# A change to a kernel

A Trainium2 kernel in raw Bass. Each change is traced through the code before it is run; then its result is given, and at the end why.

## The inputs

From the reference program:

~~~python
kernel_name = 'mk_sandwich_d1_jaxref_r8_bd52fb'
_drawn_inputs = setup_inputs
def setup_inputs(seed: int=0):
    np.random.seed(seed)
    _w = jnp.asarray
    def _L0_attn_setup():
        import jax, jax.numpy as jnp
        import numpy as np
        B, S, E, H = (2, 256, 256, 16)
        NOPE, ROPE, VD = (128, 64, 128)
        QH = NOPE + ROPE
        LORA = 64
        ROPE_THETA = 10000.0
        EPS = 1e-06
        def _rope(xp, cos, sin):
            d2 = xp.shape[-1] // 2
            x1, x2 = (xp[..., :d2], xp[..., d2:])
            return jnp.concatenate([x1 * cos - x2 * sin, x2 * cos + x1 * sin], axis=-1)
        key = jax.random.key(seed)
        ks = jax.random.split(key, 5)
        sd = lambda n: 1.0 / np.sqrt(n)
        return {'x': jax.random.normal(ks[0], (B, S, E), jnp.float32), 'wq': jax.random.normal(ks[1], (E, H * QH), jnp.float32) * sd(E), 'wkv_a': jax.random.normal(ks[2], (E, LORA + ROPE), jnp.float32) * sd(E), 'wkv_b': jax.random.normal(ks[3], (LORA, H * (NOPE + VD)), jnp.float32) * sd(LORA), 'wo': jax.random.normal(ks[4], (H * VD, E), jnp.float32) * sd(H * VD), 'kv_norm_scale': jnp.ones((LORA,), jnp.float32)}
    _L0_attn_in = _L0_attn_setup()
    def _L0_ffn_setup():
        import jax, jax.numpy as jnp
        import numpy as np
        B, S, H = (1, 128, 256)
        F = 128
        E = 16
        K = 2
        NS = 1
        ROUTE_SCALE = 1.0
        key = jax.random.key(seed)
        ks = jax.random.split(key, 8)
        def w(k, shape, fan_in):
            return jax.random.normal(k, shape, jnp.float32) * fan_in ** (-0.5)
        return {'hidden_states': jax.random.normal(ks[0], (B, S, H), jnp.float32), 'gate_w': w(ks[1], (H, E), H), 'expert_bias': jnp.zeros((E,), jnp.float32), 'shared_gate_w': w(ks[2], (H, F * NS), H), 'shared_up_w': w(ks[3], (H, F * NS), H), 'shared_down_w': w(ks[4], (F * NS, H), F * NS), 'experts_gate_up': w(ks[5], (E, H, 2 * F), H), 'experts_down': w(ks[6], (E, F, H), F)}
    _L0_ffn_in = _L0_ffn_setup()
    _d = {'L0_attn_x': _L0_attn_in['x'], 'L0_attn_wq': _L0_attn_in['wq'], 'L0_attn_wkv_a': _L0_attn_in['wkv_a'], 'L0_attn_wkv_b': _L0_attn_in['wkv_b'], 'L0_attn_wo': _L0_attn_in['wo'], 'L0_attn_kv_norm_scale': _L0_attn_in['kv_norm_scale'], 'L0_ffn_gate_w': _L0_ffn_in['gate_w'], 'L0_ffn_expert_bias': _L0_ffn_in['expert_bias'], 'L0_ffn_shared_gate_w': _L0_ffn_in['shared_gate_w'], 'L0_ffn_shared_up_w': _L0_ffn_in['shared_up_w'], 'L0_ffn_shared_down_w': _L0_ffn_in['shared_down_w'], 'L0_ffn_experts_gate_up': _L0_ffn_in['experts_gate_up'], 'L0_ffn_experts_down': _L0_ffn_in['experts_down']}
    _x0 = _d['L0_attn_x']
    _d['L0_attn_x'] = jax.random.normal(jax.random.fold_in(jax.random.key(seed), 1), (1, 2048, 256), dtype=_x0.dtype)
    del _x0
    return _d
def setup_inputs(seed=0):
    import zlib
    import numpy as np
    out = dict(_drawn_inputs(seed))
    spreads = {'L0_attn_kv_norm_scale': (1.0, 0.2), 'L0_ffn_expert_bias': (0.0, 0.1)}
    factors = {}
    for name, (base, spread) in spreads.items():
        noise = np.random.default_rng([zlib.crc32(name.encode()), seed]).standard_normal(out[name].shape)
        drawn = base * np.exp(spread * noise) if base else spread * noise
        out[name] = jnp.asarray(drawn.astype(out[name].dtype))
    for name, factor in factors.items():
        out[name] = (out[name] * factor).astype(out[name].dtype)
    return out
~~~

## The kernel

This version passes the check below. Parts that the changes do not touch are left out, as marked.

~~~python
from contextlib import ExitStack
import concourse.bass as bass
from concourse import mybir
F32 = mybir.dt.float32
F16 = mybir.dt.float16
BF16 = mybir.dt.bfloat16
U32 = mybir.dt.uint32
ALU = mybir.AluOpType
ACT = mybir.ActivationFunctionType
AX = mybir.AxisListType
P = 128
S, E = 2048, 256
NT = S // P
KE = E // P
H, NOPE, ROPE, VD, LORA = 16, 128, 64, 128, 64
QH = NOPE + ROPE
DK = LORA + ROPE
NP = H // 2
CQ = 512
NC = S // CQ
TC = CQ // P
HG = 4
QG = TC * H // HG
# ... lines 24 to 30 stand in the diff
SM_SCALE = float(QH) ** -0.5
LN_EPS, RMS_EPS = 1e-5, 1e-6
# ... lines 33 to 39 stand in the diff
C_ID, C_COS, C_SIN = 0, P, P + NT * ROPE // 2
C_SEL = C_SIN + NT * ROPE
# ... lines 42 to 47 left out
def attention_moe(nc, x, wq, wkv_a, wkv_b, wo, kv_scale, gate_w, bias, sh_gate, sh_up, sh_down,
                  ex_gu, ex_down, c32_d, c16_d, out):
    with ExitStack() as ctx:
        def sb(name, shape, dt=F32):
            return ctx.enter_context(nc.sbuf_tensor(name, shape, dt))
# ... lines 53 to 59 stand in the diff
        xnTl = sb("xnTl", [P, KE, S], F16)
        WQh = sb("WQh", [P, KE, H * DK], F16)
        WQl = sb("WQl", [P, KE, H * DK], F16)
        WO = sb("WO", [P, NP, E])
        kv = sb("kv", [P, NT, DK])
        KTh = sb("KTh", [P, S], F16)
        KTl = sb("KTl", [P, S], F16)
        WEh = sb("WEh", [P, NX, KE * 2 * F + E], F16)
# ... lines 68 to 71 left out
        mv = sb("mv", [P, NT, 2])
        var = sb("var", [P, NT])
# ... lines 74 to 81 stand in the diff
        sgb = sb("sgb", [P, TC, NE])
# ... lines 83 to 96 left out
        A = sb("A", [P, 8192])
        B = sb("B", [P, 4096])
        C = sb("C", [P, 4096])
        D = sb("D", [P, 4096])
# ... lines 101 to 103 left out
        QTh = A[:, 0:4096].bitcast(F16)
        QTl = A[:, 4096:8192].bitcast(F16)
# ... lines 106 to 112 stand in the diff
        hx = B[:, 3328:3584].rearrange("p (r f) -> p r f", r=2)
        hh = B[:, 3584:3712].bitcast(F16).rearrange("p (r c) -> p r c", r=2)
        hl = B[:, 3712:3840].bitcast(F16).rearrange("p (r c) -> p r c", r=2)
# ... lines 116 to 125 left out
        ropB = C[:, 2560:3072].rearrange("p (r h c) -> p r h c", r=2, h=HG)
# ... lines 127 to 134 stand in the diff
        kvtA = kvt[:, 0:2048].bitcast(F32).rearrange("p (t c) -> p t c", t=NT)
        kvtB = kvt[:, 2048:4096].bitcast(F32).rearrange("p (t c) -> p t c", t=NT)
        ident = c32[:, C_ID:C_ID + P]
# ... lines 138 to 155 stand in the diff
        xn_ready, xt_ready, xh_done, xl_done = map(sem, ("xn_ready", "xt_ready", "xh_done", "xl_done"))
        kva_ready, kva_done = map(sem, ("kva_ready", "kva_done"))
        kfin_ready, kt_ready, kh_done, kl_done = map(sem, ("kfin_ready", "kt_ready", "kh_done", "kl_done"))
        wt_ready, wt_done, wf_ready, wfh_done, wfl_done = map(sem, (
# ... lines 160 to 170 stand in the diff
        raw_gu_in = [sem(f"raw_gu_in_{r}") for r in range(2)]
        raw_dn_in = [sem(f"raw_dn_in_{r}") for r in range(2)]
        shared_in, raw_hi, raw_lo = map(sem, ("shared_in", "raw_hi", "raw_lo"))
        den_ready, t1_ready, on_ready, t2_ready, ont_ready, mo_ready, ysb_ready = map(sem, (
# ... lines 175 to 182 left out
        xg_in = [sem(f"xg_in_{r}") for r in range(XR)]
        res_out = [sem(f"res_out_{r}") for r in range(XR)]
        ex_ready, exh_done, exl_done, gu_ready, silu_done, h_ready, ht_ready, hh_done, hl_done, dn_done, yo_ready = map(
            sem, ("ex_ready", "exh_done", "exl_done", "gu_ready", "silu_done", "h_ready", "ht_ready", "hh_done",
                  "hl_done", "dn_done", "yo_ready"))
# ... lines 188 to 207 stand in the diff
        x1_tiles = x1_d.rearrange("(t p) e -> p t e", p=P)
# ... lines 209 to 218 left out
        def _(sp):
# ... lines 220 to 228 left out
            def load_expert(e, r):
                sp.wait_ge(raw_lo, e + 2)
                slot = 1 - r
# ... lines 232 to 234 left out
            for qc in range(NC):
                tiles = slice(qc * TC, (qc + 1) * TC)
                if qc == NC - 1:
                    sp.wait_ge(q_ready, NC * QG)
                    for k in range(KE):
                        c = k * 2 * F
                        sp.dma_start(stage[:, 0, c:c + F], sh_gate[k * P:(k + 1) * P, :]).then_inc(shared_in, 16)
                        sp.dma_start(stage[:, 0, c + F:c + 2 * F], sh_up[k * P:(k + 1) * P, :]).then_inc(shared_in, 16)
                    sp.dma_start(stage[:, 0, KE * 2 * F:], sh_down).then_inc(shared_in, 16)
# ... lines 244 to 251 stand in the diff
                sp.dma_start(x1_tiles[:, tiles, :], x1).then_inc(rows_out, 16)
            def load_own(n):
                if n >= XR:
                    sp.wait_ge(ex_ready, n - XR + 1)
                sp.dma_start(xg[:, n % XR, :], xn2_tiles[:, n, :]).then_inc(row_in[n % XR], 16)
# ... lines 257 to 274 left out
            for g in range(NC):
# ... lines 276 to 286 left out
                sp.dma_start(parts_of(g, 1), x1_tiles[:, tiles, :]).then_inc(own_in[g], 16)
            for g in range(NC):
                sp.wait_ge(out_ready, 2 * (g + 1))
                sp.dma_start(out_tiles[:, g * TC:(g + 1) * TC, :], parts_of(g, 0)).then_inc(out_done, 16)
            sp.wait_ge(out_done, 16 * NC)
# ... lines 292 to 315 stand in the diff
                for dst, src in ((slice(0, HR), slice(HR, ROPE)), (slice(HR, ROPE), slice(0, HR))):
                    sine = sinT[:, qc * TC + tile, dst].unsqueeze(1).broadcast_to([P, HG, HR])
                    ins = nc.gpsimd.tensor_tensor(ropB[:, g % 2, :, dst], pe_of(g)[:, :, src], sine, ALU.mult)
# ... lines 319 to 361 left out
        def _(act):
# ... lines 363 to 369 left out
            def copy(dst, src, scale=1.0):
                return nc.scalar.activation(dst, src, ACT.Copy, scale=scale)
# ... lines 372 to 383 left out
            for h in range(H + 1):
# ... lines 385 to 389 left out
                if h > 0:
# ... lines 391 to 399 left out
                    if KT_AFTER < g <= KT_AFTER + NT // TC:
                        b = g - KT_AFTER - 1
                        act.wait_ge(kt_ready, b + 1)
                        copy(KTh[:, b * CQ:(b + 1) * CQ], ps[:, b, :]).then_inc(kh_done, 1)
                    if g == PE_AFTER:
# ... lines 405 to 429 stand in the diff
                copy(WEh[:, 2 * p + r, :], stage[:, 1 - r, :], WS).then_inc(raw_hi, 1)
# ... lines 431 to 441 left out
            for qc in range(NC):
# ... lines 443 to 449 left out
                def q_high(tile, g):
                    n = qc * QG + tile * HG + g
                    act.wait_ge(qt_ready, n + 1)
                    dst = QTh.rearrange("p (h q) -> p h q", h=H)[:, 4 * g:4 * g + 4, bass.ds(tile * P, P)]
# ... lines 454 to 466 left out
                    act.wait_ge(rows_out, 32 * qc)
# ... lines 468 to 475 stand in the diff
                        copy(OnT[:, j % 2, 4 * b:4 * b + 4, :],
# ... lines 477 to 522 left out
            def last_norm(k, g, first, n):
# ... lines 524 to 527 left out
                for j in range(first, n):
                    t, acc = g * TC + j, parts_of(g, 0)[:, j]
# ... lines 530 to 534 left out
        def _(dve):
            steps = [0]
            def link(ins):
                steps[0] += 1
# ... lines 539 to 556 stand in the diff
            V.scalar_tensor_tensor(out=wsml[:, :, :], in0=wsm[:, :, :], scalar=WS, in1=wsmh[:, :, :],
                                   op0=ALU.mult, op1=ALU.subtract).then_inc(small_lo, 1)
            roots = [0]
            def inv_std(n, eps, scale=1.0, src=None, first=0):
# ... lines 561 to 610 left out
            for g in range(H):
# ... lines 612 to 623 left out
                if g == PE_AFTER:
                    dve.wait_ge(pe_hi, 1)
                    V.scalar_tensor_tensor(
                        out=WQl[:, :, :].rearrange("p k (h c) -> p (k h) c", c=DK)[:, :, LORA:],
                        in0=wq_raw.rearrange("p k h c -> p (k h) c")[:, :, NOPE:], scalar=WS,
# ... lines 629 to 636 stand in the diff
                if not isinstance(n, int) or n >= 2:
                    dve.wait_ge(rope_done, n - 1)
                halves = [P, HG, 2, HR]
                V.tensor_tensor(ropA[:, g % 2].rearrange("p h (x c) -> p h x c", x=2),
                                pe_of(g).rearrange("p h (x c) -> p h x c", x=2),
                                cosT[:, qc * TC + tile, :].unsqueeze(1).unsqueeze(1).broadcast_to(halves),
                                ALU.mult).then_inc(cos_done, 1)
            def q_low(qc, tile, g):
                n = qc * QG + tile * HG + g
                dve.wait_ge(qh_done, n + 1)
                dst = [t.rearrange("p (h q) -> p h q", h=H)[:, 4 * g:4 * g + 4, bass.ds(tile * P, P)]
# ... lines 648 to 709 stand in the diff
            def cut_expert(p, r):
                e = 2 * p + r
                dve.wait_ge(raw_hi, e + 2)
                V.scalar_tensor_tensor(out=WEl[:, e, :], in0=stage[:, 1 - r, :], scalar=WS, in1=WEh[:, e, :],
                                       op0=ALU.mult, op1=ALU.subtract).then_inc(raw_lo, 1)
# ... lines 715 to 796 left out
            for qc in range(NC):
                for k in range(QG + 2):
# ... lines 799 to 808 left out
                    if qc and k == 9:
# ... lines 810 to 823 stand in the diff
                                           op0=ALU.mult, op1=ALU.subtract).then_inc(raw_lo, 1)
                pair(qc, 0)
                with dve.Fori(1, NP - 1) as p:
# ... lines 827 to 845 left out
            which, col = scr[:, 1536:1536 + MT], scr[:, 1600:1600 + MT]
# ... lines 847 to 858 left out
            def list_of_tile():
                done = scr[:, 512:512 + MT * NE].rearrange("p (m e) -> p m e", e=NE)
# ... lines 861 to 961 left out
        def _(pe):
            T = nc.tensor
            def three(dst, ah, al, bh, bl, first=True, last=True):
                T.matmul(dst, ah, bh, start=first, stop=False)
                T.matmul(dst, ah, bl, start=False, stop=False)
                return T.matmul(dst, al, bh, start=False, stop=last)
# ... lines 968 to 1037 left out
            for qc in range(NC):
# ... lines 1039 to 1058 left out
                for k in range(QG + 2):
# ... lines 1060 to 1064 left out
                        turn_xn2(qc - 1)
                    if qc and k == 4:
# ... lines 1067 to 1160 stand in the diff
                    ins = T.matmul(ps[:, BK_M, 0:H * TC], selL[:, b, :], parts[:, :, :, b],
                                   start=(b == 0), stop=(b == 3))
                ins.then_inc(den_ready, 1)
                pe.wait_ge(o_free, CR_O + (qc + 1) * NP)
# ... lines 1165 to 1264 left out
def constants():
# ... lines 1266 to 1273 left out
    c[:, C_SIN:C_SEL] = np.concatenate([-sin, sin], 1).reshape(NT, P, ROPE).transpose(1, 0, 2).reshape(P, -1)
    sel = np.zeros((P, TC, P), np.float32)
    for b in range(TC):
# ... lines 1277 to 1293 stand in the diff
        'L0_ffn_shared_down_w', 'L0_ffn_experts_gate_up', 'L0_ffn_experts_down']
def kernel(**inputs):
# ... lines 1296 to 1303 left out
    for name, a in given.items():
        arrays[f"in_{name}"] = a
        args.append(nc.dram_tensor(f"in_{name}", a.shape, _mybir.dt.from_np(a.dtype), kind="ExternalInput").ap())
    args.append(nc.dram_tensor("out_0", (1, S, E), F32, kind="ExternalOutput").ap())
# ... lines 1308 to 1310 left out
~~~

## The check

Each version is built for the chip and then run in the instruction-level simulator with its race detector on. The run must end, and the outputs must be finite and agree with the reference within bounds. A version can fail by a data race, a semaphore race, a deadlock, NaN or inf, wrong values, a read of memory that it has not written, or a refusal by the build. The simulator fills memory that was never written with NaN and refuses most reads of bytes that still belong to an earlier tile.

## Change 1, to the kernel above

~~~diff
--- before.py
+++ after.py
@@ -24,7 +24,6 @@
 NE, F = 16, 128
 NX = NE + 1
 TOPK = 2
-SHIFT_FROM = 2
 MT = (TOPK * S + NE * (P - 1)) // P + 1
 GT = NT + MT
 XR = 4
@@ -33,7 +32,7 @@
 WS = 64.0
 RAW = KE * 2 * F + E
 LAG = 2
-ST_RING, MX_RING, P_RING = 4, 2, 8
+ST_RING, P_RING = 2, 4
 KT_AFTER, PE_AFTER = 7, 12
 NEG = -1e30
 OUT_PARTS = [(g, j, j + TC // 2) for g in range(NC) for j in (0, TC // 2)]
@@ -53,7 +52,7 @@
         def sem(name):
             return ctx.enter_context(nc.semaphore(name))
         c32 = sb("c32", [P, C_END])
-        c16 = sb("c16", [P, (7 + TC) * P], BF16)
+        c16 = sb("c16", [P, 7 * P], BF16)
         kvs = sb("kvs", [P, LORA])
         biasb = sb("biasb", [P, NE])
         xnTh = sb("xnTh", [P, KE, S], F16)
@@ -74,8 +73,8 @@
         std = sb("std", [P, NT])
         rstd = sb("rstd", [P, NT])
         shiftb = sb("shiftb", [P, NT])
-        mxp = sb("mxp", [P, 2, TC, NC])
-        mrow = sb("mrow", [P, 2, TC])
+        seeds = sb("seeds", [P, 32])
+        mrow = sb("mrow", [P, 2, TC], BF16)
         Lp = sb("Lp", [P, H, CQ // 32])
         rL = sb("rL", [P, H, TC])
         sig = sb("sig", [P, TC, NE])
@@ -106,7 +105,7 @@
         On = A[:, 1024:3072].rearrange("p (r c) -> p r c", r=2)
         OnT = A[:, 3072:5120].rearrange("p (r n c) -> p r n c", r=2, n=NP)
         xs = B[:, :].rearrange("p (t e) -> p t e", t=NT)
-        Pr = B[:, :].rearrange("p (r q) -> p r q", r=P_RING)
+        Pr = B[:, :].rearrange("p (r s q) -> p r s q", r=P_RING, s=2)
         xg = B[:, 0:1024].rearrange("p (r e) -> p r e", r=XR)
         yo = B[:, 1024:2048].rearrange("p (r e) -> p r e", r=XR)
         sg = B[:, 3072:3328].rearrange("p (r f) -> p r f", r=2)
@@ -127,8 +126,7 @@
         OT = C[:, :]
         wo_raw = D[:, 0:4096].rearrange("p (h e) -> p h e", h=H)
         Pacc = D[:, 0:2048].rearrange("p (r s q) -> p r s q", r=2, s=2)
-        Dm = D[:, 2048:3072].bitcast(BF16).rearrange("p (r s q) -> p r s q", r=2, s=2)
-        minus_m = D[:, 3072:4096].rearrange("p (r q) -> p r q", r=2)
+        minus_m = D[:, 2048:4096].rearrange("p (r s q) -> p r s q", r=2, s=2)
         stage = xnTl[:, :, :].rearrange("p k s -> p (k s)").bitcast(F32)[:, 0:2 * RAW].rearrange("p (r c) -> p r c", r=2)
         kvt = WEl[:, 0:6, :].rearrange("p a b -> p (a b)")
         wsm = WEl[:, 8, 0:2 * KE * (DK + NE)].bitcast(F32).rearrange("p (k c) -> p k c", k=KE)
@@ -138,18 +136,24 @@
         cosT = c32[:, C_COS:C_SIN].rearrange("p (t c) -> p t c", t=NT)
         sinT = c32[:, C_SIN:C_SEL].rearrange("p (t c) -> p t c", t=NT)
         selL = c32[:, C_SEL:C_BLK].rearrange("p (b m) -> p b m", b=TC)
-        negblk = c16[0:TC, 7 * P:11 * P].rearrange("p (j q) -> p j q", j=TC)
         iota = c32[:, C_IOTA:C_TOK]
         token = c32[:, C_TOK:C_ROW]
         row_id = c32[:, C_ROW:C_TILE]
         tile_id = c32[:, C_TILE:C_END]
-        identb, mask_qk, mask_kq, ones4, zerob, before, onesb = (c16[:, i * P:(i + 1) * P] for i in range(7))
+        identb, mask_qk, mask_kq, negident, zerob, before, onesb = (c16[:, i * P:(i + 1) * P] for i in range(7))
         xn2_d = nc.dram_tensor("xn2_rows", (S, E), F32, kind="Internal").ap()
         x1_d = nc.dram_tensor("x1_rows", (S, E), F32, kind="Internal").ap()
         res_d = nc.dram_tensor("results", (GT * P, E), F32, kind="Internal").ap()
         map_d = nc.dram_tensor("token_map", (NE * S, 1), F32, kind="Internal").ap()
         ps = ctx.enter_context(nc.psum_tensor("ps", [P, 8, 512], F32))
-        BK_O, BK_M = 6, 7
+        BK_X, BK_O, BK_M = 4, 6, 7
+        def rough(qc):
+            if qc == NC - 1:
+                pools = [w[:, :, :].rearrange("p k c -> p (k c)") for w in (WQh, WQl)]
+            else:
+                whole = WEh[:, :, :].rearrange("p a b -> p (a b)")
+                pools = [whole[:, 0:4096], whole[:, 4096:8192]]
+            return [w.bitcast(BF16).rearrange("p (r t q) -> p r t q", r=2, t=TC) for w in pools]
         in_const, in_wa, in_wq, in_wkvb, in_wo = map(sem, ("in_const", "in_wa", "in_wq", "in_wkvb", "in_wo"))
         in_x = [sem(f"in_x_{g}") for g in range(NC)]
         var_ready, std_ready = map(sem, ("var_ready", "std_ready"))
@@ -160,11 +164,10 @@
             "wt_ready", "wt_done", "wf_ready", "wfh_done", "wfl_done"))
         small_hi, small_lo, pe_hi, pe_lo = map(sem, ("small_hi", "small_lo", "pe_hi", "pe_lo"))
         dve_seq = sem("dve_seq")
-        dm_zero = sem("dm_zero")
         q_ready, q_done, cos_done, sin_done, rope_done, qt_ready, qh_done, ql_done = map(sem, (
             "q_ready", "q_done", "cos_done", "sin_done", "rope_done", "qt_ready", "qh_done", "ql_done"))
-        mx_ready, mx_free, m_ready, mt_ready, d_ready = map(sem, (
-            "mx_ready", "mx_free", "m_ready", "mt_ready", "d_ready"))
+        mx_ready, mx_out, mx_step, m_ready = map(sem, (
+            "mx_ready", "mx_out", "mx_step", "m_ready"))
         wide_ready, wide_done, shifted = map(sem, ("wide_ready", "wide_done", "shifted"))
         st_ready, exp_done, pv_done, sum_done, l_done, o_free = map(sem, (
             "st_ready", "exp_done", "pv_done", "sum_done", "l_done", "o_free"))
@@ -188,20 +191,54 @@
         own_in = [sem(f"own_in_{g}") for g in range(NC)]
         got_in = [sem(f"got_in_{k}") for k in range(len(OUT_PARTS))]
         shift_ready, normed, out_ready, out_done = map(sem, ("shift_ready", "normed", "out_ready", "out_done"))
-        CR_EXP, CR_PV, CR_SUM, CR_MX, CR_L, CR_O, CR = ST_RING, P_RING, P_RING, MX_RING, 2, 1, 2
-        def units(qc):
-            return 2 * TC * (qc + 1)
-        def spread_slots(qc):
-            return (units(qc) + 3, units(qc) + 5) if qc >= SHIFT_FROM else ()
-        def shifts(qc, p):
-            return (first_unit(qc) - first_unit(SHIFT_FROM)) // 2 + p * (units(qc) // 2)
-        def spreads(qc, p):
-            return 2 * ((qc - SHIFT_FROM) * NP + p)
+        CR_EXP, CR_PV, CR_SUM, CR_MX, CR_M, CR_L, CR_O, CR = ST_RING, P_RING, P_RING, 1, 2, 2, 1, 2
+        def tiles_of(qc):
+            return TC * (qc + 1)
+        def batch(qc, b):
+            s, r = b // (tiles_of(qc) // 2), b % (tiles_of(qc) // 2)
+            kc, i0 = r // 2, 2 * (r % 2)
+            return s, kc, i0, CQ if kc < qc else P * (i0 + 2)
+        def rough_bank(p, b):
+            return (BK_X, 0, 2)[b % 3] if isinstance(p, int) and p == 0 else BK_X
+        def folds(qc):
+            return qc + 4 if qc else 3
+        def step_incs(qc, k):
+            if qc == 0:
+                return (3, 1, 0)[k]
+            return ((1,) * (qc - 1) + (TC, 1, 1, 1, 0))[k]
+        def folds_before(qc, s, k):
+            return s * sum(step_incs(qc, i) for i in range(folds(qc))) + sum(step_incs(qc, i) for i in range(k))
+        def step_base(qc, p):
+            return sum(NP * folds_before(q, 2, 0) for q in range(qc)) + p * folds_before(qc, 2, 0)
+        def step_needs(qc, s, k):
+            last = s * (qc + 1) + (min(k + 1, qc) if qc else 0)
+            return 2 * last + 2
+        def early(qc):
+            n, every = tiles_of(qc), {0: (1, 2), 1: (2, 3), 2: (3, 4), 3: (3, 4)}[qc]
+            out, b = [], 0
+            for kt in range(n):
+                take = min(n - b, 2 if kt % every[0] == 0 else 1)
+                out.append(range(b, b + take))
+                b += take
+            return out
+        def spread_at(qc):
+            n = tiles_of(qc)
+            return (n - 3, n - 1) if qc > 1 else (n - 2, n - 1)
+        def refine_at(qc):
+            n, out, todo = tiles_of(qc), [], [(s, k) for s in range(2) for k in range(folds(qc))]
+            done = 0
+            for kt in range(n):
+                now = []
+                while todo and step_needs(qc, *todo[0]) <= done and (len(now) < 2 or kt == n - 1):
+                    now.append(todo.pop(0))
+                out.append(now)
+                done += len(early(qc)[kt])
+            return out
         HR = ROPE // 2
         def pe_of(g):
             return qs[:, g, :].rearrange("p (h c) -> p h c", c=DK)[:, :, LORA:]
-        def first_unit(qc):
-            return sum(NP * units(q) for q in range(qc))
+        def first_kt(qc):
+            return sum(NP * tiles_of(q) for q in range(qc))
         x_tiles = x.rearrange("b (t p) e -> p (b t) e", p=P)
         out_tiles = out.rearrange("b (t p) e -> p (b t) e", p=P)
         xn2_tiles = xn2_d.rearrange("(t p) e -> p t e", p=P)
@@ -244,8 +281,8 @@
                     with sp.Fori(0, NE // 2) as i:
                         for r in range(2):
                             load_expert(2 * i + r, r)
-                sp.wait_ge(pv_done, CR_PV + first_unit(qc + 1))
-                sp.wait_ge(sum_done, CR_SUM + first_unit(qc + 1))
+                sp.wait_ge(pv_done, CR_PV + first_kt(qc + 1))
+                sp.wait_ge(sum_done, CR_SUM + first_kt(qc + 1))
                 sp.dma_start(xr, x_tiles[:, tiles, :]).then_inc(xr_in, 16)
                 sp.wait_ge(xn2_ready, (qc + 1) * TC)
                 sp.dma_start(xn2_tiles[:, tiles, :], lnt).then_inc(rows_out, 16)
@@ -292,24 +329,24 @@
         @block.gpsimd
         def _(pool):
             def add_up(qc, p, half):
-                KT = TC * (qc + 1)
-                n0 = first_unit(qc) + p * units(qc)
+                KT = tiles_of(qc)
+                n0 = first_kt(qc) + p * KT
+                acc = Pacc[:, half]
                 pool.wait_ge(l_done, qc * NP + p + 1)
                 for kt in range(1, KT):
                     c0 = max(kt - TC * qc, 0) * P
-                    for s in range(2):
-                        n, i = n0 + 2 * kt + s, 2 * kt + s
-                        pool.wait_ge(exp_done, CR_EXP + n + 1)
-                        acc = Pacc[:, half, s, :]
-                        if kt == 1:
-                            ins = nc.gpsimd.tensor_tensor(acc[:, c0:], Pr[:, s, c0:], Pr[:, i, c0:], ALU.add)
-                            if c0:
-                                ins = nc.gpsimd.tensor_copy(acc[:, 0:c0], Pr[:, s, 0:c0])
-                            ins.then_inc(sum_done, 1 + 2 * s)
+                    pool.wait_ge(exp_done, CR_EXP + n0 + kt + 1)
+                    if kt == 1:
+                        ins = nc.gpsimd.tensor_tensor(acc[:, :, c0:], Pr[:, 0, :, c0:], Pr[:, 1, :, c0:], ALU.add)
+                        if c0:
+                            ins.then_inc(sum_done, 1)
+                            nc.gpsimd.tensor_copy(acc[:, :, 0:c0], Pr[:, 0, :, 0:c0]).then_inc(sum_done, 1)
                         else:
-                            pool.wait_ge(sum_done, CR_SUM + n - 1)
-                            nc.gpsimd.tensor_tensor(acc[:, c0:], acc[:, c0:], Pr[:, i % P_RING, c0:],
-                                                    ALU.add).then_inc(sum_done, 1)
+                            ins.then_inc(sum_done, 2)
+                    else:
+                        pool.wait_ge(sum_done, CR_SUM + n0 + kt)
+                        nc.gpsimd.tensor_tensor(acc[:, :, c0:], acc[:, :, c0:], Pr[:, kt % P_RING, :, c0:],
+                                                ALU.add).then_inc(sum_done, 1)
             def rotate(qc, tile, g):
                 n = qc * QG + tile * HG + g
                 pool.wait_ge(q_done, CR + n + 1)
@@ -405,25 +442,55 @@
                         act.wait_ge(in_wq, 16)
                         copy(WQh[:, :, :].rearrange("p k (h c) -> p (k h) c", c=DK)[:, :, LORA:],
                              wq_raw.rearrange("p k h c -> p (k h) c")[:, :, NOPE:], WS).then_inc(pe_hi, 1)
-            def scores_to_probs(qc, p):
-                KT = TC * (qc + 1)
-                n0 = first_unit(qc) + p * units(qc)
-                cuts = (KT, KT + 6)
-                for i in range(2 * KT):
-                    n = n0 + i
-                    c0 = max(i // 2 - TC * qc, 0) * P
-                    if i % 2 == 0 or qc < SHIFT_FROM:
-                        act.wait_ge(st_ready, n + 1)
-                    else:
-                        act.wait_ge(shifted, shifts(qc, p) + i // 2 + 1)
+            def ring_free(qc, p, g):
+                if g >= 0:
+                    act.wait_ge(mx_step, step_base(qc, p) + folds_before(qc, g // qc, g % qc + 1))
+                elif isinstance(p, int) and p == 0:
+                    act.wait_ge(mx_step, step_base(qc, 0))
+                else:
+                    g += 2 * qc
+                    act.wait_ge(mx_step, step_base(qc, p - 1) + folds_before(qc, g // qc, g % qc + 1))
+            def take_rough(qc, p, b):
+                s, kc, i0, w = batch(qc, b)
+                base, ring = rough(qc)
+                act.wait_ge(mx_ready, first_kt(qc) + p * tiles_of(qc) + b + 1)
+                if kc == 0:
+                    act.wait_ge(m_ready, 2 * (qc * NP + p) + s + 1)
+                    dst = base[:, s]
+                else:
+                    ring_free(qc, p, s * qc + kc - 3)
+                    dst = ring[:, (s * qc + kc - 1) % 2]
+                bk = rough_bank(p, b)
+                copy(dst[:, i0:i0 + 2, 0:w], ps[:, bk:bk + 2, 0:w]).then_inc(mx_out, 1)
+            def widen(qc, p, s):
+                act.wait_ge(wide_ready, 2 * (qc * NP + p) + s + 1)
+                copy(minus_m[:, p % 2, s, :], ps[:, BK_M, :]).then_inc(wide_done, 1)
+            def values_out(qc, p):
+                act.wait_ge(pv_done, CR_PV + first_kt(qc) + (p + 1) * tiles_of(qc))
+                copy(OT[:, bass.ds(p * CQ, CQ)], ps[:, BK_O, :]).then_inc(o_free, 1)
+            def scores_to_probs(qc, p, ahead=True, behind=True):
+                KT = tiles_of(qc)
+                n0 = first_kt(qc) + p * KT
+                cuts = (KT // 2, KT - 5)
+                for kt in range(KT):
+                    n = n0 + kt
+                    c0 = max(kt - TC * qc, 0) * P
+                    new = early(qc)[kt] if ahead else ()
+                    if len(new):
+                        take_rough(qc, p + 1, new[0])
+                    act.wait_ge(shifted, n + 1)
                     act.wait_ge(pv_done, n + 1)
                     act.wait_ge(sum_done, n + 1)
-                    nc.scalar.activation(Pr[:, i % P_RING, c0:], ps[:, i % ST_RING, c0:], ACT.Exp,
-                                         scale=SM_SCALE).then_inc(exp_done, 1)
-                    if qc == NC - 1 and i in cuts:
-                        cut_expert(p, cuts.index(i))
-                act.wait_ge(pv_done, CR_PV + n0 + 2 * KT)
-                copy(OT[:, bass.ds(p * CQ, CQ)], ps[:, BK_O, :]).then_inc(o_free, 1)
+                    nc.scalar.activation(Pr[:, kt % P_RING, :, c0:], ps[:, 2 * (kt % ST_RING):2 * (kt % ST_RING) + 2, c0:],
+                                         ACT.Exp, scale=SM_SCALE).then_inc(exp_done, 1)
+                    if kt == LAG - 1 and behind:
+                        values_out(qc, p - 1)
+                    if len(new) > 1:
+                        take_rough(qc, p + 1, new[1])
+                    if ahead and kt in spread_at(qc):
+                        widen(qc, p + 1, spread_at(qc).index(kt))
+                    if qc == NC - 1 and kt in cuts:
+                        cut_expert(p, cuts.index(kt))
             def cut_expert(p, r):
                 act.wait_ge(raw_gu_in[1 - r], (p + 1) * 16)
                 act.wait_ge(raw_dn_in[1 - r], (p + 1) * 16)
@@ -468,8 +535,16 @@
                 if qc == NC - 1:
                     act.wait_ge(shared_in, 80)
                     copy(WEh[:, NE, :], stage[:, 0, :], WS).then_inc(raw_hi, 1)
-                with act.Fori(0, NP) as p:
+                for b in range(tiles_of(qc)):
+                    take_rough(qc, 0, b)
+                    if b == 3 * tiles_of(qc) // 4 - 1:
+                        widen(qc, 0, 0)
+                widen(qc, 0, 1)
+                scores_to_probs(qc, 0, behind=False)
+                with act.Fori(1, NP - 1) as p:
                     scores_to_probs(qc, p)
+                scores_to_probs(qc, NP - 1, ahead=False)
+                values_out(qc, NP - 1)
                 def turned(j):
                     for b in range(2):
                         act.wait_ge(t2_ready, (qc * TC + j) * 2 + b + 1)
@@ -539,18 +614,19 @@
                 ins.then_inc(dve_seq, 1)
                 dve.wait_ge(dve_seq, steps[0])
             V = nc.vector
-            V.memset(mxp[:, 0, 0, 0:1], 0.0).then_inc(exp_done, CR_EXP)
-            V.memset(mxp[:, 0, 0, 1:2], 0.0).then_inc(pv_done, CR_PV)
-            V.memset(mxp[:, 0, 0, 2:3], 0.0).then_inc(sum_done, CR_SUM)
-            V.memset(mxp[:, 0, 0, 3:4], 0.0).then_inc(mx_free, CR_MX)
-            V.memset(mxp[:, 0, 1, 0:1], 0.0).then_inc(l_done, CR_L)
-            V.memset(mxp[:, 0, 1, 1:2], 0.0).then_inc(o_free, CR_O)
-            V.memset(mxp[:, 0, 1, 2:3], 0.0).then_inc(raw_lo, 2)
+            V.memset(seeds[:, 0:1], 0.0).then_inc(exp_done, CR_EXP)
+            V.memset(seeds[:, 1:2], 0.0).then_inc(pv_done, CR_PV)
+            V.memset(seeds[:, 2:3], 0.0).then_inc(sum_done, CR_SUM)
+            V.memset(seeds[:, 3:4], 0.0).then_inc(mx_out, CR_MX)
+            V.memset(seeds[:, 4:5], 0.0).then_inc(m_ready, CR_M)
+            V.memset(seeds[:, 6:7], 0.0).then_inc(l_done, CR_L)
+            V.memset(seeds[:, 7:8], 0.0).then_inc(o_free, CR_O)
+            V.memset(seeds[:, 8:9], 0.0).then_inc(raw_lo, 2)
             for i, two_slots in enumerate((q_done, ql_done, exl_done, gu_ready, h_ready, ht_ready, hl_done, dn_done,
                                            yo_ready)):
-                V.memset(mxp[:, 1, i // NC, i % NC:i % NC + 1], 0.0).then_inc(two_slots, CR)
+                V.memset(seeds[:, 9 + i:10 + i], 0.0).then_inc(two_slots, CR)
             for r in range(XR):
-                V.memset(mxp[:, 0, 2, r:r + 1], 0.0).then_inc(res_out[r], 16)
+                V.memset(seeds[:, 18 + r:19 + r], 0.0).then_inc(res_out[r], 16)
             link(V.memset(counts[:, 0, :], 0.0))
             V.memset(expert_i[:, 0:NT], NE)
             dve.wait_ge(small_hi, 1)
@@ -629,8 +705,6 @@
                         in1=WQh[:, :, :].rearrange("p k (h c) -> p (k h) c", c=DK)[:, :, LORA:],
                         op0=ALU.mult, op1=ALU.subtract).then_inc(pe_lo, 1)
             dve.wait_ge(wf_ready, H)
-            V.memset(D[:, 2048:3072], 0.0).then_inc(dm_zero, 1)
-            dve.wait_ge(dm_zero, 1)
             def cosines(qc, tile, g):
                 n = qc * QG + tile * HG + g
                 dve.wait_ge(q_done, CR + n + 1)
@@ -648,62 +722,58 @@
                        for t in (QTh, QTl)]
                 V.tensor_tensor(dst[1], ps[:, 2 + g % 2, :].rearrange("p (h q) -> p h q", h=HG), dst[0],
                                 ALU.subtract).then_inc(ql_done, 1)
-            def subtrahend(qc, p, s):
-                k = (qc * NP + p) * 2 + s
-                dve.wait_ge(mt_ready, k + 1)
-                rows = ps[0:TC, BK_M, s * P:(s + 1) * P].unsqueeze(1).broadcast_to([TC, TC, P])
-                V.tensor_tensor(Dm[0:TC, p % 2, s, :].rearrange("p (j q) -> p j q", j=TC), rows, negblk,
-                                ALU.mult).then_inc(d_ready, 1)
-            def maxima(qc, p, j):
-                U = units(qc)
-                n0 = first_unit(qc) + p * U
-                s, i4, kc = j // (U // 2), j % (U // 2) // (qc + 1), j % (qc + 1)
-                w = CQ if kc < qc else P * (i4 + 1)
-                dve.wait_ge(mx_ready, n0 + j + 1)
-                V.tensor_reduce(mxp[:, s, i4, kc:kc + 1], ps[:, 4 + j % MX_RING, 0:w], AX.X,
-                                ALU.max).then_inc(mx_free, 1)
-                if j % (U // 2) == U // 2 - 1:
-                    dve.wait_ge(mx_free, CR_MX + n0 + (s + 1) * U // 2)
-                    V.tensor_reduce(mrow[:, s, :], mxp[:, s, :, 0:qc + 1], AX.X, ALU.max).then_inc(m_ready, 1)
-            def widen(qc, p, h):
-                dve.wait_ge(wide_ready, spreads(qc, p) + h + 1)
-                V.tensor_copy(minus_m[:, p % 2, h * CQ // 2:(h + 1) * CQ // 2],
-                              ps[:, BK_M, CQ // 2:]).then_inc(wide_done, 1)
+            def refine(qc, p, s, k):
+                base, ring = rough(qc)
+                acc, chunk = base[:, s], ring[:, (s * qc + k) % 2]
+                done = step_base(qc, p) + folds_before(qc, s, k)
+                if k:
+                    dve.wait_ge(mx_step, done)
+                if k < max(qc, 1):
+                    dve.wait_ge(mx_out, CR_MX + first_kt(qc) + p * tiles_of(qc) + step_needs(qc, s, k))
+                if k == folds(qc) - 1:
+                    used = 2 * (qc * NP + p) + s - 1
+                    if not isinstance(used, int) or used > 0:
+                        dve.wait_ge(wide_ready, used)
+                    V.tensor_reduce(mrow[:, s, :], acc[:, :, 0:P // 2], AX.X, ALU.max).then_inc(m_ready, 1)
+                elif k >= max(qc, 1):
+                    h = (P // 2) << (folds(qc) - 2 - k)
+                    V.tensor_tensor(acc[:, :, 0:h], acc[:, :, 0:h], acc[:, :, h:2 * h], ALU.max).then_inc(mx_step, 1)
+                elif qc == 0:
+                    V.tensor_tensor(acc[:, 3, 0:2 * P], acc[:, 3, 0:2 * P], acc[:, 3, 2 * P:], ALU.max
+                                    ).then_inc(mx_step, 1)
+                    V.tensor_tensor(acc[:, 2, 0:P], acc[:, 2, 0:P], acc[:, 2, 2 * P:3 * P], ALU.max
+                                    ).then_inc(mx_step, 1)
+                    dve.wait_ge(mx_step, done + 2)
+                    V.tensor_tensor(acc[:, 1:, 0:P], acc[:, 1:, 0:P], acc[:, 1:, P:2 * P], ALU.max
+                                    ).then_inc(mx_step, 1)
+                elif k == qc - 1:
+                    for i in range(TC):
+                        w = P * (i + 1)
+                        V.tensor_tensor(acc[:, i, 0:w], acc[:, i, 0:w], chunk[:, i, 0:w], ALU.max
+                                        ).then_inc(mx_step, 1)
+                else:
+                    V.tensor_tensor(acc, acc, chunk, ALU.max).then_inc(mx_step, 1)
             def shift(qc, p, kt):
                 c0 = max(kt - TC * qc, 0) * P
-                i = 2 * kt + 1
                 if kt == 0:
-                    dve.wait_ge(wide_done, spreads(qc, p + 1))
-                dve.wait_ge(st_ready, first_unit(qc) + p * units(qc) + i + 1)
-                V.tensor_tensor(ps[:, i % ST_RING, c0:], ps[:, i % ST_RING, c0:], minus_m[:, p % 2, c0:],
+                    dve.wait_ge(wide_done, 2 * (qc * NP + p) + 2)
+                dve.wait_ge(st_ready, first_kt(qc) + p * tiles_of(qc) + kt + 1)
+                bk = 2 * (kt % ST_RING)
+                V.tensor_tensor(ps[:, bk:bk + 2, c0:], ps[:, bk:bk + 2, c0:], minus_m[:, p % 2, :, c0:],
                                 ALU.add).then_inc(shifted, 1)
             def pair(qc, p, ahead=True, sums=None):
-                KT, U = TC * (qc + 1), units(qc)
-                slot = 0
-                def between():
-                    nonlocal slot
+                KT = tiles_of(qc)
+                for kt in range(KT):
+                    shift(qc, p, kt)
                     if ahead:
-                        if slot < U:
-                            maxima(qc, p + 1, slot)
-                        if slot == U // 2 + 2:
-                            subtrahend(qc, p + 1, 0)
-                        if slot == U + 1:
-                            subtrahend(qc, p + 1, 1)
-                        if slot in spread_slots(qc):
-                            widen(qc, p + 1, spread_slots(qc).index(slot))
-                    if slot == U // 4 + 1 and sums is not None:
+                        for s, k in refine_at(qc)[kt]:
+                            refine(qc, p + 1, s, k)
+                    if kt == KT // 4 and sums is not None:
                         part_sums(qc, sums)
-                    slot += 1
-                for kt in range(KT):
-                    between()
-                    if qc >= SHIFT_FROM:
-                        shift(qc, p, kt)
-                    between()
-                    between()
                     if qc == NC - 1 and kt in (KT - 6, KT - 3):
                         cut_expert(p, int(kt == KT - 3))
             def part_sums(qc, p):
-                dve.wait_ge(sum_done, CR_SUM + first_unit(qc) + (p + 1) * units(qc))
+                dve.wait_ge(sum_done, CR_SUM + first_kt(qc) + (p + 1) * tiles_of(qc))
                 V.tensor_reduce(Lp[:, bass.ds(2 * p, 2), :],
                                 Pacc[:, p % 2].rearrange("p s (b c) -> p s b c", c=32),
                                 AX.X, ALU.add, apply_transpose=True).then_inc(l_done, 1)
@@ -810,14 +880,9 @@
                         places(qc - 1)
                     if qc and k == 12:
                         shares(qc - 1)
-                for j in range(units(qc)):
-                    maxima(qc, 0, j)
-                    if j == units(qc) // 2 + 2:
-                        subtrahend(qc, 0, 0)
-                subtrahend(qc, 0, 1)
-                if qc >= SHIFT_FROM:
-                    for h in range(2):
-                        widen(qc, 0, h)
+                for s in range(2):
+                    for k in range(folds(qc)):
+                        refine(qc, 0, s, k)
                 if qc == NC - 1:
                     dve.wait_ge(raw_hi, 1)
                     V.scalar_tensor_tensor(out=WEl[:, NE, :], in0=stage[:, 0, :], scalar=WS, in1=WEh[:, NE, :],
@@ -1067,94 +1132,80 @@
                         logits(qc - 1)
                     if qc and k == 8:
                         ranks(qc - 1)
-                KT, U = TC * (qc + 1), units(qc)
-                def max_unit(p, j):
-                    s, i4, kc = j // (U // 2), j % (U // 2) // (qc + 1), j % (qc + 1)
-                    w = CQ if kc < qc else P * (i4 + 1)
-                    b = 4 + j % MX_RING
-                    pe.wait_ge(mx_free, first_unit(qc) + p * U + j + 1)
-                    ins = T.matmul(ps[:, b, 0:w], QTh[:, bass.ds((2 * p + s) * CQ + i4 * P, P)],
-                                   KTh[:, kc * CQ:kc * CQ + w], start=True, stop=(kc < qc))
-                    if kc == qc:
-                        ins = T.matmul(ps[:, b, w - P:w], identb, mask_qk, start=False, stop=True)
+                KT = tiles_of(qc)
+                def rough_batch(p, b):
+                    s, kc, i0, _ = batch(qc, b)
+                    n = first_kt(qc) + p * KT + b
+                    bk = rough_bank(p, b)
+                    pe.wait_ge(mx_out, n + 1 if bk == BK_X and b == 0 or not isinstance(p, int) or p
+                               else first_kt(qc) + max(b - 2, 0) + 1)
+                    for i in range(2):
+                        w = CQ if kc < qc else P * (i0 + i + 1)
+                        wide = w if qc else P * (i0 + 2)
+                        ins = T.matmul(ps[:, bk + i, 0:wide], QTh[:, bass.ds((2 * p + s) * CQ + (i0 + i) * P, P)],
+                                       KTh[:, kc * CQ:kc * CQ + wide], start=True, stop=(kc < qc))
+                        if kc == qc:
+                            ins = T.matmul(ps[:, bk + i, w - P:w], identb, mask_qk, start=False, stop=True)
                     ins.then_inc(mx_ready, 1)
-                def turn_max(p, s):
-                    k = (qc * NP + p) * 2 + s
-                    pe.wait_ge(m_ready, k + 1)
-                    if qc or s or not isinstance(p, int) or p:
-                        pe.wait_ge(d_ready, k)
-                    T.transpose(ps[0:TC, BK_M, s * P:(s + 1) * P], mrow[:, s, :], ident).then_inc(mt_ready, 1)
-                def score_unit(p, i):
-                    kt, s = i // 2, i % 2
+                def spread(p, s):
+                    k = 2 * (qc * NP + p) + s
+                    pe.wait_ge(m_ready, CR_M + k + 1)
+                    if not isinstance(k, int) or k:
+                        pe.wait_ge(wide_done, k)
+                    for j in range(TC):
+                        ins = T.matmul(ps[:, BK_M, j * P:(j + 1) * P], mrow[:, s, j:j + 1].broadcast_to([P, P]),
+                                       negident, start=True, stop=True)
+                    ins.then_inc(wide_ready, 1)
+                def scores(p, kt):
                     j = kt - TC * qc
                     c0 = max(j, 0) * P
-                    dst = ps[:, i % ST_RING, c0:]
-                    q = bass.ds((2 * p + s) * CQ + c0, CQ - c0)
                     keys = slice(kt * P, (kt + 1) * P)
-                    row = s == 0 or qc < SHIFT_FROM
-                    if i < 2 and row:
-                        pe.wait_ge(d_ready, (qc * NP + p) * 2 + s + 1)
-                    pe.wait_ge(exp_done, first_unit(qc) + p * U + i + 1)
-                    ins = three(dst, KTh[:, keys], KTl[:, keys], QTh[:, q], QTl[:, q], True, not row and j < 0)
-                    if row:
-                        ins = T.matmul(dst, ones4, Dm[:, p % 2, s, c0:], start=False, stop=(j < 0))
-                    if j >= 0:
-                        ins = T.matmul(ps[:, i % ST_RING, c0:c0 + P], identb, mask_kq, start=False, stop=True)
+                    pe.wait_ge(exp_done, first_kt(qc) + p * KT + kt + 1)
+                    for s in range(2):
+                        bk = 2 * (kt % ST_RING) + s
+                        q = bass.ds((2 * p + s) * CQ + c0, CQ - c0)
+                        ins = three(ps[:, bk, c0:], KTh[:, keys], KTl[:, keys], QTh[:, q], QTl[:, q], True, j < 0)
+                        if j >= 0:
+                            ins = T.matmul(ps[:, bk, c0:c0 + P], identb, mask_kq, start=False, stop=True)
                     ins.then_inc(st_ready, 1)
-                def spread(p, h):
-                    pe.wait_ge(d_ready, (qc * NP + p) * 2 + 2)
-                    k = spreads(qc, p) + h
-                    if not isinstance(k, int) or k:
-                        pe.wait_ge(wide_done, k)
-                    T.matmul(ps[:, BK_M, CQ // 2:], ones4, Dm[:, p % 2, 1, h * CQ // 2:(h + 1) * CQ // 2],
-                             start=True, stop=True).then_inc(wide_ready, 1)
                 def values(p, kt):
                     c0 = max(kt - TC * qc, 0) * P
                     if kt == 0:
                         pe.wait_ge(o_free, qc * NP + p + 1)
+                    pe.wait_ge(exp_done, CR_EXP + first_kt(qc) + p * KT + kt + 1)
                     for s in range(2):
-                        i = 2 * kt + s
-                        pe.wait_ge(exp_done, CR_EXP + first_unit(qc) + p * U + i + 1)
-                        T.matmul(ps[LORA * s:LORA * (s + 1), BK_O, c0:], kv[:, kt, 0:LORA],
-                                 Pr[:, i % P_RING, c0:], start=(kt == 0), stop=(kt == KT - 1)).then_inc(pv_done, 1)
-                def pair(p, ahead):
-                    slot = 0
-                    def between():
-                        nonlocal slot
-                        if ahead:
-                            if slot < U:
-                                max_unit(p + 1, slot)
-                            if slot == U // 2 + 2:
-                                turn_max(p + 1, 0)
-                            if slot == U + 1:
-                                turn_max(p + 1, 1)
-                            if slot in spread_slots(qc):
-                                spread(p + 1, spread_slots(qc).index(slot))
-                            slot += 1
+                        ins = T.matmul(ps[LORA * s:LORA * (s + 1), BK_O, c0:], kv[:, kt, 0:LORA],
+                                       Pr[:, kt % P_RING, s, c0:], start=(kt == 0), stop=(kt == KT - 1))
+                    ins.then_inc(pv_done, 1)
+                def pair(p, ahead=True, behind=True):
                     for kt in range(KT):
-                        score_unit(p, 2 * kt)
-                        between()
-                        score_unit(p, 2 * kt + 1)
-                        between()
+                        new = early(qc)[kt] if ahead else ()
+                        scores(p, kt)
+                        if len(new):
+                            rough_batch(p + 1, new[0])
                         if kt >= LAG:
                             values(p, kt - LAG)
-                        between()
-                    for kt in range(KT - LAG, KT):
-                        values(p, kt)
+                        elif behind:
+                            values(p - 1, KT - LAG + kt)
+                        if len(new) > 1:
+                            rough_batch(p + 1, new[1])
+                        if ahead and kt in spread_at(qc):
+                            spread(p + 1, spread_at(qc).index(kt))
                 pe.wait_ge(ql_done, CR + (qc + 1) * QG)
                 if qc:
                     pe.wait_ge(where_ready, qc)
-                for j in range(U):
-                    max_unit(0, j)
-                    if j == U // 2 + 2:
-                        turn_max(0, 0)
-                turn_max(0, 1)
-                if qc >= SHIFT_FROM:
-                    for h in range(2):
-                        spread(0, h)
-                with pe.Fori(0, NP - 1) as p:
-                    pair(p, True)
-                pair(NP - 1, False)
+                for b in range(KT):
+                    rough_batch(0, b)
+                    if b == 3 * KT // 4 - 1:
+                        spread(0, 0)
+                spread(0, 1)
+                pe.wait_ge(mx_out, CR_MX + first_kt(qc) + KT)
+                pair(0, behind=False)
+                with pe.Fori(1, NP - 1) as p:
+                    pair(p)
+                pair(NP - 1, ahead=False)
+                for kt in range(KT - LAG, KT):
+                    values(NP - 1, kt)
                 pe.wait_ge(l_done, CR_L + (qc + 1) * NP)
                 parts = Lp[:, :, :].rearrange("p h (j b) -> p h j b", b=4)
                 for b in range(4):
@@ -1277,17 +1328,14 @@
         for a in range(4):
             sel[32 * a + np.arange(32), b, 32 * b + np.arange(32)] = 1
     c[:, C_SEL:C_BLK] = sel.reshape(P, -1)
-    blk = np.zeros((P, TC, P), np.float32)
-    for j in range(TC):
-        blk[j, j] = -1
     c[:, C_IOTA:C_TOK] = np.arange(NE)
     c[:, C_TOK:C_ROW] = np.arange(P)[:, None] + P * np.arange(NT)
     c[:, C_ROW:C_TILE] = np.arange(P)[:, None] + P * np.arange(2)
     c[:, C_TILE:C_END] = np.arange(MT)
     row, col = np.arange(P)[:, None], np.arange(P)[None]
-    ones4 = np.broadcast_to(row < TC, (P, P))
-    b16 = np.concatenate([row == col, (col > row) * NEG, (col < row) * NEG, ones4, np.zeros((P, P)), row < col,
-                          np.ones((P, P)), blk.reshape(P, -1)], 1)
+    negident = -1.0 * (row == col)
+    b16 = np.concatenate([row == col, (col > row) * NEG, (col < row) * NEG, negident, np.zeros((P, P)), row < col,
+                          np.ones((P, P))], 1)
     return c, (b16.astype(np.float32).view(np.uint32) >> 16).astype(np.uint16)
 _INS = ['L0_attn_x', 'L0_attn_wq', 'L0_attn_wkv_a', 'L0_attn_wkv_b', 'L0_attn_wo', 'L0_attn_kv_norm_scale',
         'L0_ffn_gate_w', 'L0_ffn_expert_bias', 'L0_ffn_shared_gate_w', 'L0_ffn_shared_up_w',
~~~

### Trace

1. Hunks in order.
- Constants: `SHIFT_FROM` and `MX_RING` go; `ST_RING` 4 to 2, `P_RING` 8 to 4. An entry is now both heads of one key tile.
- `c16` shrinks to 7 blocks; `mxp` becomes `seeds`; `mrow` becomes BF16.
- `Pr` is [4, 2, 512] in B; `minus_m` is [2, 2, 512] in D[2048:4096]; `Dm` goes.
- `negident` replaces `ones4`; `rough(qc)` places bf16 maxima in WEh (qc 0 to 2) or WQh/WQl (qc 3); `BK_X` is 4.
- Semaphores: `mx_free`, `mt_ready`, `d_ready`, `dm_zero` go; `mx_out`, `mx_step` arrive. New count helpers.
- sp: `first_kt` waits. Pool: `add_up` takes both heads at once, with new `sum_done` increments.
- ACT: `take_rough`, `widen`, deferred `values_out`. DVE: seeds, `refine`, `shift` over two banks. PE: `rough_batch`, `spread`, `scores`, `values`. Host constants.

2. Shapes. `Pr` is 4*2*512 = 4096 columns of B. `minus_m` is 2*2*512 = 2048, ending at D 4096. WQh holds 2*16*128 = 4096 two-byte elements, equal to 2*4*512. WEh holds 17*1280 = 21760, and 8192 are used. Seeds run over columns 0 to 4, 6 to 8, 9 to 17 and 18 to 21 of 32. `c16` and the host concatenation both have 7 blocks.

3. Does anyone else use the WEh or WQ bytes meanwhile? For qc 3, ACT writes WQh after `act.wait_ge(mx_ready, ...)`, which PE raises after its q matmuls; TensorE matmuls complete in program order. Experts enter WEh only at qc 3, when the pools are WQh and WQl; `WEh[:, NE, :]` starts at 20480. Early aliases in left-out lines cannot be checked.

4. `spread`: out[m, n] = sum over k of `mrow[k]` * `negident[k, n]` = -mrow[n], the same on every partition. Four `start=True` groups in one bank only clear bits; nothing accumulates afterwards, so data survive. A bf16 maximum is harmless, because the same shift divides out of numerator and sum.

5. `refine` arithmetic. For qc=0: fold 0 reduces row 3 from 512 to 256, row 2's third block into its first, then rows 1 to 3 to 128; fold 1 has h = 64 << 0 = 64; fold 2 reduces 64. Increments 3, 1, 0 match `step_incs`. For qc=3: folds 0 and 1 give 1 each, fold 2 gives 4, then h = 256, 128, 64, then the reduce: (1,1,4,1,1,1,0), seven folds as `folds` says.

6. Does the diagonal copy read unwritten columns? For qc=1, b=2, row 0 writes 128 columns and the copy takes 256. Those columns hold old finite data from full-width use (bank 2 had four 128-wide transposes), and the fold reads only `0:w`. For qc=0, `wide` is `P * (i0 + 2)`, so both rows are written.

7. Ring of two chunks. Chunk c = s*qc + kc - 1 waits on g = c - 2, and `folds_before(qc, g // qc, g % qc + 1)` counts that fold in. For negative g the previous pair is used, with 2*qc added, which keeps parity. The base waits `m_ready >= 2*idx + s + 1`; with seed 2 this means 2*idx + s - 1 reduces done, exactly the previous pair's reduce of the same s.

8. Banks. For p=0 the batches use 4, 0, 2 in turn; b=3 waits `mx_out` first+2, so batch 0 has been copied. Before `pair(0)` PE waits `CR_MX + first_kt(qc) + KT`. For later pairs `n + 1` means all n earlier copies are done, so bank 4 is free. Scores entry n waits `exp_done >= n + 1`, so exp n-2 is finished.

9. Deadlock, qc=0: `early` gives 2, 2, 0, 0; `refine_at` gives none, (0,0)(0,1), (0,2)(1,0), (1,1)(1,2); `spread_at` gives 2 and 3. PE at kt=2 issues scores(2) before `spread`, and DVE reaches (0,2) after shift(2): no cycle. For qc=3 the last fold of s=0 is at kt 8 and of s=1 at kt 14, with spreads at 13 and 15. Batch 14 is taken at kt 10 and needs fold (1,0), done at kt 9. Startup: `spread(0, 0)` comes after 12 batches and needs 8. Every wait is met.

10. `minus_m`: `widen(p+1)` overwrites the slot of p-1, whose shifts ACT has already waited for. `mrow` is rewritten after `wide_ready >= 2*idx + s - 1`, the previous spread of that s. Both close.

11. `values_out(p-1)` at kt=1 waits for all values of p-1; PE issues the last of them in its own kt=1, needing nothing from ACT beyond exps and rough copies that ACT makes before it. `values(p, 0)` comes at kt=2, after `o_free` can rise.

12. Pool. An exp of entry n waits `sum_done >= n + 1`; with seed 4 that is n - 3 released entries, so entry n-4 must be fully read. At kt=1 with c0 nonzero (only qc=0, c0=128) the code is `ins.then_inc(sum_done, 1)` on the add of columns 128 on, then `tensor_copy(acc[:, :, 0:c0], Pr[:, 0, :, 0:c0]).then_inc(sum_done, 1)`. What does the first increment release?

13. By hand, qc=0, p=0, n0=0. Seed 4. The add ends: `sum_done` = 5. The copy, which still reads slot 0 columns 0 to 127 of both heads, brings 6. The next pair's kt=0 is n=4, slot 4 % 4 = 0, c0=0, and it waits `sum_done >= 5`. The add alone meets that. The exp writes all of `Pr[:, 0]`, including the 128 columns the copy reads.

14. Does another wait order the copy before that exp? Its others are `shifted` 5, `pv_done` 5 and, just before, `mx_ready` and `m_ready` in `take_rough`. Shift(p+1, 0) waits `wide_done` and `st_ready`; scores waits `exp_done`. `part_sums(p)`, which waits the full `sum_done`, comes in pair p+1 at kt == KT // 4 = 1, after shift 0. `l_done` follows it. So no chain holds the Pool copy. The removed code put its increment on the copy, after both reads; the new one releases between them. In time the copy is short and the exp comes much later, so values would survive; only order is missing.

15. For kt=2, Pool itself waits 4 + n0 + 2, covering both instructions. For qc>0 c0 is 0 and one add carries 2, so the hole exists only in the first chunk.

16. Weighing: the counts of the maxima, folds, spreads and banks all close. The one fault met is the early `sum_done` increment at qc=0, which leaves the Pool read of `Pr[:, 0, :, 0:128]` unordered with ACT's exp of the next pair. It repeats for every pair of that chunk and does not depend on data. A detector that credits a wait only with the increments it needs should report it; one that joins everything already arrived would let it through. The forecast is a data race.

Verdict before the run: it fails with a data race (chance of passing: 42 in 100).

### Result

The version failed with a data race.

~~~text
RaceCondition: Single-core race (core 0)
WRITE(B) without proper synchronization with prior op READ(B) which is Pool instruction #55, but this WRITE is only synchronized with Pool instructions through #54.
Prior Instruction I-538 :  PL TensorCopy out=[dt.float32@D_set:[[4096, 128], [512, 2], [1, 128]]] in=[dt.float32@B_set:[[4096, 128], [512, 2], [1, 128]]]  update:S[sum_done]++1
Current Instruction I-1979 : ACT Activation wait:S[sum_done]>=R[Activation_tmp_1974] out=[dt.float32@B_set:[[4096, 128], [1, 1024]]] in=[dt.float32@ps_set:[[4096, 128], [1, 1024]], 0, 0.07216878364870322, 0] func=ActivationFunctionType.Exp  update:S[exp_done]++1
~~~

## Trying a fix

Steps 12 and 13 found this fault. Pool instruction #55, I-538, is the `tensor_copy` reading `Pr[:, 0, :, 0:c0]`; #54 is the preceding add, whose early `sum_done` increment already satisfies the wait of I-1979, the `Exp` overwriting slot 0 across both heads, 1024 columns.

~~~diff
--- before.py
+++ after.py
@@ -340,8 +340,6 @@
                         ins = nc.gpsimd.tensor_tensor(acc[:, :, c0:], Pr[:, 0, :, c0:], Pr[:, 1, :, c0:], ALU.add)
                         if c0:
-                            ins.then_inc(sum_done, 1)
-                            nc.gpsimd.tensor_copy(acc[:, :, 0:c0], Pr[:, 0, :, 0:c0]).then_inc(sum_done, 1)
-                        else:
-                            ins.then_inc(sum_done, 2)
+                            ins = nc.gpsimd.tensor_copy(acc[:, :, 0:c0], Pr[:, 0, :, 0:c0])
+                        ins.then_inc(sum_done, 2)
                     else:
                         pool.wait_ge(sum_done, CR_SUM + n0 + kt)
~~~

The count now goes from `n0 + 4` to `n0 + 6` only when the copy ends, so the next pair's wait for `n0 + 5` covers both Pool reads. Totals stay the same. Entries 2 and 3 need at most `n0 + 4`, and Pool's wait for `n0 + 6` follows the copy, so no deadlock arises. The remaining risk is a fault hidden later, perhaps in an alias on a left-out line. Chance of passing: 82 in 100.

The patched version passed the check.

The run confirms that one increment of 2 on the last reader orders both reads before the next writer, and that nothing behind it trips the check; the patched version was not run on a chip. The patch cures the fault and keeps the whole change. It gives up only the add's early unit, which freed the slot too soon. Placing the copy first and the full increment on the add would be another order; no run tested it.

## Why change 1 failed

The rule, from the message: a wait orders only the instructions whose increments it needs and what is ordered before them. Before the change the add had no increment and the copy carried the release, `1 + 2 * s`, so no writer could pass between them. Each Q7 core does its share of the add before the copy, so the copy's completion covers both.

A chip is exposed too: the Trainium skill's architecture page calls unsynced concurrent access a real hazard. That values would change is not run, and unlikely, since the copy closely follows the add.

The trace in hindsight. Steps 12 to 14 decided it, by the right cause.

False numbers, harmless to the verdict:
- Step 2, "WEh holds 17*1280 = 21760": a row is 2*2*128 + 256 = 768, so 17*768 = 13056.
- Step 3, "`WEh[:, NE, :]` starts at 20480": 16*768 = 12288. The 8192 elements used still fit below it.

The result settles step 16's doubt: the detector credits only the increments that a wait needs. Step 16's "It repeats for every pair of that chunk" goes too far. The copy of the last pair, p=7, is ordered: `pe.wait_ge(l_done, CR_L + (qc + 1) * NP)` needs its `part_sums`, which waits for the full `sum_done`, and the `mx_ready` that ACT awaits before the first exp of qc=1 comes later on PE.

Step 3 left early aliases open, and step 6's "four 128-wide transposes" rests partly on left-out lines; the patched version raised no complaint there in the simulator. No second fault showed.

To carry over. When one release of several units is split over two instructions that read the same ring slot, count which increment meets the next writer's wait; if the first suffices and no other wait covers it, the second read is unordered.
